# A change to a kernel

A Trainium2 kernel in raw Bass. Each change is traced through the code before it is run; then its result is given, and at the end why.

## The kernel

This version passes the check below. Parts that the changes do not touch are left out, as marked.

~~~python
from contextlib import ExitStack
import concourse.bass as bass
from concourse import mybir
F32 = mybir.dt.float32
F32R = mybir.dt.float32r
BF16 = mybir.dt.bfloat16
ALU = mybir.AluOpType
ACT = mybir.ActivationFunctionType
AX_X = mybir.AxisListType.X
P = 128
ROUND = 12582912.0
def adaln_ffn_program(
    nc: bass.Bass,
    x: bass.AP,
    x_t: bass.AP,
    cond_t: bass.AP,
    style_w: bass.AP,
    style_b: bass.AP,
    mod_w: bass.AP,
    mod_bias: bass.AP,
    w1_t: bass.AP,
    conv_w: bass.AP,
# ... lines 23 to 34 left out
):
    TOKENS, C = x.shape
    BATCHES = cond_t.shape[1]
    SEQ = TOKENS // BATCHES
    HID = w1_t.shape[2]
    RANK = dec_b.shape[2]
    CK = C // P
    HC = HID // P
    GT = 512
    GROUPS = TOKENS // GT
    GB = GT // SEQ
    TT = GT // P
    KP = 32
    WN = HID * C
    GAIN = float(P) ** -0.5
    POOL_MUL = 4
    DVE_MUL = HC - POOL_MUL
    with ExitStack() as ctx:
        def sb(name, shape, dt=F32):
            return ctx.enter_context(nc.sbuf_tensor(name, shape, dt))
        def pb(name, shape):
            return ctx.enter_context(nc.psum_tensor(name, shape, F32))
        def sem(name):
            return ctx.enter_context(nc.semaphore(name))
        xs = sb("xs", [P, GROUPS * TT * C])
        xs_t = xs[:, :].rearrange("p (g n) -> p g n", g=GROUPS)
        decw_s = xs[:, 0:RANK * C].rearrange("p (k c) -> p k c", k=RANK)
        cond_s = sb("cond_s", [P, BATCHES])
# ... lines 63 to 116 left out
        raw = {
            "w1": hid[:, 0:4, :].rearrange("p a b -> p (a b)"),
            "w2": hid[:, 4:8, :].rearrange("p a b -> p (a b)"),
            "fc": gelu[:, 1, 0:4, :].rearrange("p a b -> p (a b)"),
            "proj": gelu[:, 1, 4:8, :].rearrange("p a b -> p (a b)"),
        }
# ... lines 123 to 151 left out
        y_psum = sem("y_psum")
        y_scaled = sem("y_scaled")
        y_clipped = sem("y_clipped")
        y_maxed = sem("y_maxed")
# ... lines 156 to 173 left out
        hq_ready = sem("hq_ready")
        w2_psum = sem("w2_psum")
        x1_ready = sem("x1_ready")
        x1_kept = sem("x1_kept")
# ... lines 178 to 180 left out
        z_psum = sem("z_psum")
        z_biased = sem("z_biased")
        z_high = sem("z_high")
        z_split = sem("z_split")
# ... lines 185 to 193 left out
        def wait_past(eng, s, n):
            if not isinstance(n, int) or n > 0:
                eng.wait_ge(s, n)
        def num(g):
            j, s = g
            return s if isinstance(j, int) and j == 0 else 2 * j + s
        def half_of(g):
            j, s = g
            return s // 2 if isinstance(j, int) and j == 0 else j + s // 2
        def schedule(eng, step, first_loop=3):
            last_loop = first_loop + (GROUPS - 1 - first_loop) // 2 * 2
            first = first_loop % 2
            for i in range(-1, first_loop):
                step(0, i)
            with eng.Fori(first_loop // 2, last_loop // 2) as j:
                step(j, first)
                step(j, first + 1)
            for i in range(last_loop, GROUPS + 2):
                step(0, i)
        def stages(j, s):
            def at(d):
                if isinstance(j, int) and not 0 <= s + d < GROUPS:
                    return None
                return (j, s + d)
            return at(1), at(0), at(-1), at(-2)
        block = ctx.enter_context(nc.Block())
        @block.sync
        def _(sp):
            sp.dma_start(cond_s[:, :], cond_t).then_inc(ld_style, 16)
            sp.dma_start(stylew_s, style_w).then_inc(ld_style, 16)
            sp.dma_start(styleb_s[:, :], style_b).then_inc(ld_style, 16)
            sp.dma_start(modw_s[:, :, :], mod_w).then_inc(ld_mod, 16)
            sp.dma_start(bias_s[:, :], mod_bias.to_broadcast([P, C])).then_inc(ld_mod, 16)
            sp.dma_start(xt_in[:, 0, :, :], x_t[:, :, 0:GT]).then_inc(ld_xt[0], 16)
            sp.dma_start(raw["w1"], w1_t.rearrange("p a b -> p (a b)")).then_inc(ld_w["w1"], 16)
            sp.dma_start(raw["w2"], w2_t.rearrange("p a b -> p (a b)")).then_inc(ld_w["w2"], 16)
            sp.dma_start(convw_s[:, :, :], conv_w).then_inc(ld_conv, 16)
            sp.dma_start(convb_s[:, :], conv_b).then_inc(ld_conv, 16)
            sp.dma_start(xt_in[:, 1, :, :], x_t[:, :, GT:2 * GT]).then_inc(ld_xt[1], 16)
            sp.dma_start(decw_s, dec_w).then_inc(ld_dec, 16)
            sp.dma_start(decb_s[:, :, :], dec_b).then_inc(ld_dec, 16)
            sp.dma_start(declw_s, dec_last_w).then_inc(ld_dec, 16)
            sp.dma_start(declb_s[:, :], dec_last_b).then_inc(ld_dec, 16)
            sp.dma_start(raw["fc"], fc_t.rearrange("p a b -> p (a b)")).then_inc(ld_w["fc"], 16)
            sp.dma_start(raw["proj"], proj_t.rearrange("p a b -> p (a b)")).then_inc(ld_w["proj"], 16)
            sp.dma_start(v_s, v_t).then_inc(ld_ln, 16)
            sp.dma_start(lnw_s[:, :], ln_w).then_inc(ld_ln, 16)
            sp.dma_start(lnb_s[:, :], ln_b).then_inc(ld_ln, 16)
            sp.wait_ge(u_ready, 9)
            for g in range(GROUPS):
                sp.dma_start(xs_t[:, g, :].rearrange("p (t c) -> p t c", t=TT),
                             x[g * GT:(g + 1) * GT, :].rearrange("(t p) c -> p t c", p=P)).then_inc(ld_x, 16)
            def step(j, s):
                _, b, _, e = stages(j, s)
                if b is not None and not (isinstance(j, int) and s + 2 >= GROUPS):
                    g = num(b)
                    sp.wait_ge(xm_ready, CK * g + CK)
                    sp.dma_start(xt_in[:, s % 2, :, :], x_t[:, :, bass.ds(g * GT + 2 * GT, GT)])\
                      .then_inc(ld_xt[s % 2], 16)
                if e is not None:
                    g = num(e)
                    sp.wait_ge(out_ready, TT * g + TT)
                    sp.dma_start(out[bass.ds(g * GT, GT), :].rearrange("(t p) c -> p t c", p=P),
                                 xs[:, bass.ds(g * TT * C, TT * C)].rearrange("p (t c) -> p t c", t=TT))\
                      .then_inc(stored, 16)
            schedule(sp, step, first_loop=2)
            sp.wait_ge(stored, 16 * GROUPS)
        @block.gpsimd
        def _(pool):
# ... lines 263 to 270 left out
            def modulate(g):
# ... lines 272 to 282 left out
                nc.gpsimd.tensor_copy(
                    sel[:, :].rearrange("p (b t) -> p b t", b=GB),
                    ident2[:, bass.ds(n * GB, GB)].unsqueeze(2).broadcast_to([P, GB, SEQ])).then_inc(sel_ready, 1)
            def inverse_root(g, t):
                pool.wait_ge(ln_step, 4 * (TT * num(g) + t) + 4)
                nc.gpsimd.tensor_tensor(rstd[:, t:t + 1], ln_stat[:, 3, t:t + 1], minus_half[:, :], ALU.pow)\
                  .then_inc(rstd_ready, 1)
            def add_squares(g, chunks):
                n = num(g)
                total = square_sum[:, g[1] % 2, :]
                for c in chunks:
                    pool.wait_ge(square_done, HC * n + c + 1)
                    if c == 1:
                        wait_past(pool, proj_psum, TT * (n - 1))
                        nc.gpsimd.tensor_tensor(total, square[:, 0, :], square[:, 1, :], ALU.add)\
                          .then_inc(square_added, 1)
                    else:
                        pool.wait_ge(square_added, (HC - 1) * n + c - 1)
                        nc.gpsimd.tensor_tensor(total, total, square[:, c % 4, :], ALU.add)\
                          .then_inc(square_added, 1)
            def step(j, s):
                a, b, d, e = stages(j, s)
                if a is not None:
                    modulate(a)
                if d is not None:
                    n = num(d)
                    pool.wait_ge(l1_tables, 2)
                    for t in range(TT):
                        pool.wait_ge(x1_ready, TT * n + t + 1)
                        nc.gpsimd.tensor_tensor(xs[:, bass.ds(n * TT * C + t * C, C)], x1[:, t, :], lnb_proj[:, :],
                                                ALU.add).then_inc(x1_kept, 1)
                if e is not None:
                    inverse_root(e, 0)
                if d is not None:
                    add_squares(d, range(1, HC // 2))
                if e is not None:
                    inverse_root(e, 1)
                if b is not None:
                    n = num(b)
                    pool.wait_ge(scale_ready, n + 1)
                    for c in range(DVE_MUL, HC):
                        nc.gpsimd.tensor_tensor(hid[:, c, :], hid[:, c, :], scale_b[:, :], ALU.mult)\
                          .then_inc(mul_pool, 1)
                if e is not None:
                    inverse_root(e, 2)
                if d is not None:
                    add_squares(d, range(HC // 2, HC))
                if e is not None:
                    inverse_root(e, 3)
            schedule(pool, step)
        @block.scalar
        def _(act):
            act.wait_ge(setup_dve, 4)
            nc.scalar.activation(demod_b[:, 0, 0:C], demod_b[:, 1, 0:C], ACT.Sqrt).then_inc(setup_act, 1)
            for n, name in enumerate(raw):
                act.wait_ge(ld_w[name], 16)
                nc.scalar.activation(hq[:, 0:4, :].rearrange("p a b -> p (a b)"), raw[name], ACT.Abs,
                                     accum_out=wsum[:, n:n + 1]).then_inc(wsum_ready, 1)
                act.wait_ge(wsum_ready, n + 1)
            def centre_tap(n, c):
                act.wait_ge(h_psum, HC * n + c + 1)
                wait_past(act, hq_ready, HC // 2 * n)
                act.wait_ge(ld_conv, 32)
                nc.scalar.activation(hid[:, c, :], hbank[c % 4][:, :], ACT.Identity, bias=convb_s[:, c:c + 1],
                                     scale=convw_s[:, c, 1:2]).then_inc(tap1_done, 1)
            def silu(n, c):
                act.wait_ge(conv_done, HC * n + c + 1)
                nc.scalar.activation(hid[:, c, :], hid[:, c, :], ACT.Silu).then_inc(silu_done, 1)
            def take_demod(g, u):
                n = num(g)
                act.wait_ge(demod_psum, 2 * n + u + 1)
                wait_past(act, y_scaled, 2 * n)
                if isinstance(n, int) and n == 0:
                    act.wait_ge(setup_dve, 12)
                nc.scalar.activation(demod_b[:, u, :], gbank[0][:, :], ACT.Copy).then_inc(demod_ready, 1)
            def gelu_chunk(g, c):
                n, p = num(g), g[1] % 2
                act.wait_ge(f_psum, HC * n + c + 1)
                if c == 0:
                    act.wait_ge(l1_tables, 2)
                    wait_past(act, proj_psum, TT * (n - 1))
                nc.scalar.activation(gelu[:, p, c, :], hbank[c % 4][:, :], ACT.Gelu).then_inc(gelu_done, 1)
            def square_chunk(g, c):
                n, p = num(g), g[1] % 2
                act.wait_ge(gelu_done, HC * n + c + 1)
                if c >= 4:
                    act.wait_ge(square_added, (HC - 1) * n + max(c - 4, 1))
                else:
                    wait_past(act, square_added, (HC - 1) * n)
                nc.scalar.activation(square[:, c % 4, :], gelu[:, p, c, :], ACT.Square).then_inc(square_done, 1)
            def gelus(g, chunks):
                for c in chunks:
                    gelu_chunk(g, c)
                    if c > chunks[0]:
                        square_chunk(g, c - 1)
                square_chunk(g, chunks[-1])
            def step(j, s):
                a, b, d, e = stages(j, s)
                if b is not None:
                    n = num(b)
                    if isinstance(n, int) and n == 0:
                        act.wait_ge(wquant_step, 6)
                for c in range(HC):
                    if b is not None:
                        centre_tap(n, c)
                        if c >= 2:
                            silu(n, c - 2)
                    if c == 5 and d is not None:
                        m = num(d)
                        for k in range(CK):
                            act.wait_ge(x1t_psum, 2 * m + k + 1)
                            wait_past(act, z_psum, m)
                            nc.scalar.activation(x1_t[:, k, :], gbank[k][:, :], ACT.Copy).then_inc(x1t_ready, 1)
                if b is not None:
                    silu(n, HC - 2)
                    silu(n, HC - 1)
                if a is not None:
                    take_demod(a, 0)
                    take_demod(a, 1)
                if d is not None:
                    gelus(d, range(0, HC // 2))
                if b is not None:
                    act.wait_ge(u_copied, 9)
                    wait_past(act, z_psum, n)
                    for k in range(CK):
                        nc.scalar.activation(
                            u_g[:, k, :, :, :],
                            u_all[:, k, bass.ds(n * GB, GB), :].unsqueeze(2).broadcast_to([P, GB, P // KP, KP]),
                            ACT.Copy).then_inc(u_taken, 1)
                    act.wait_ge(scale_psum, n + 1)
                    wait_past(act, hq_ready, HC // 2 * n)
                    nc.scalar.activation(scale_b[:, :], gbank[0][:, :], ACT.Copy).then_inc(scale_ready, 1)
                if d is not None:
                    gelus(d, range(HC // 2, HC))
                if a is not None:
                    m = num(a)
                    for k in range(CK):
                        act.wait_ge(xqt_psum, 2 * m + k + 1)
                        wait_past(act, h_psum, HC * m)
                        nc.scalar.activation(xq_hi[:, k, :], gbank[k][:, :], ACT.Copy).then_inc(xq_hi_ready, 1)
            schedule(act, step)
        @block.vector
        def _(dve):
            dve.wait_ge(setup_pe, 1)
            for k in range(CK):
                nc.vector.tensor_scalar(style[:, k, :], hbank[0][:, k * BATCHES:(k + 1) * BATCHES], GAIN,
                                        styleb_s[:, k:k + 1], ALU.mult, ALU.add).then_inc(setup_dve, 1)
            style_sq = u_g[:, :, 0:2, :, :].rearrange("p k b q r -> p k (b q r)")[:, :, 0:2 * BATCHES]
            mod_sq = x1_t[:, :, 0:C]
            dve.wait_ge(ld_mod, 32)
            nc.vector.tensor_tensor(mod_sq, modw_s[:, :, :], modw_s[:, :, :], ALU.mult).then_inc(wscale_step, 1)
            dve.wait_ge(setup_dve, 2)
            nc.vector.tensor_tensor(style_sq[:, :, 0:BATCHES], style[:, :, :], style[:, :, :], ALU.mult)\
              .then_inc(wscale_step, 1)
            nc.vector.tensor_tensor(style_sq[:, :, BATCHES:2 * BATCHES], style[:, :, :], style[:, :, :], ALU.mult)\
              .then_inc(setup_dve, 1)
            dve.wait_ge(setup_pe, 2)
            ssum, root, t1, t2 = demod_b[:, 1, 0:C], demod_b[:, 0, 0:C], demod_b[:, 1, C:2 * C], demod_b[:, 0, C:2 * C]
            nc.vector.tensor_scalar(ssum, hbank[1][:, 0:C], 1e-8, None, ALU.add).then_inc(setup_dve, 1)
            dve.wait_ge(consts_ready, 6)
            nc.vector.tensor_tensor(ident2[:, :], ident[:, 0:BATCHES], ident[:, BATCHES:2 * BATCHES], ALU.add)\
              .then_inc(setup_dve, 1)
            dve.wait_ge(setup_act, 1)
            nc.vector.reciprocal(t1, root).then_inc(setup_dve, 1)
            dve.wait_ge(setup_dve, 6)
            nc.vector.tensor_tensor(t1, t1, ssum, ALU.mult).then_inc(setup_dve, 1)
            dve.wait_ge(setup_dve, 7)
            nc.vector.tensor_tensor(t1, t1, root, ALU.add).then_inc(setup_dve, 1)
# ... lines 451 to 464 left out
            def weight_scale(n):
                done = 5 + 4 * n
                dve.wait_ge(wtotal_ready, n + 1)
                nc.vector.tensor_scalar(wstat[:, n, 0:1], hbank[2 + n % 2][:, 0:1], 1.0 / WN, None, ALU.mult)\
                  .then_inc(wscale_step, 1)
                dve.wait_ge(wscale_step, done + 1)
                if n < 2:
                    nc.vector.tensor_scalar(wstat[:, n, 1:2], wstat[:, n, 0:1], 1e-5, None, ALU.max)\
                      .then_inc(wscale_step, 1)
                else:
                    nc.vector.tensor_scalar(wstat[:, n, 1:2], wstat[:, n, 0:1], 1e-6, None, ALU.add)\
                      .then_inc(wscale_step, 1)
                dve.wait_ge(wscale_step, done + 2)
                nc.vector.reciprocal(wstat[:, n, 2:3], wstat[:, n, 1:2]).then_inc(wscale_step, 1)
                dve.wait_ge(wscale_step, done + 3)
                nc.vector.reciprocal(wstat[:, n, 3:4], wstat[:, n, 2:3]).then_inc(wscale_step, 1)
                dve.wait_ge(wscale_step, done + 4)
            def ternary(n, name, to):
                w = raw[name]
                nc.vector.tensor_scalar(w, w, wstat[:, n, 2:3], ROUND, ALU.mult, ALU.add).then_inc(wquant_step, 1)
                dve.wait_ge(wquant_step, 3 * n + 1)
                nc.vector.tensor_scalar(w, w, -ROUND, 1.0, ALU.add, ALU.min).then_inc(wquant_step, 1)
                dve.wait_ge(wquant_step, 3 * n + 2)
                nc.vector.tensor_scalar(to, w, -1.0, None, ALU.max).then_inc(wquant_step, 1)
            def l1_setup():
# ... lines 490 to 504 left out
                weight_scale(2)
                ternary(2, "fc", raw["fc"])
                weight_scale(3)
                ternary(3, "proj", raw["proj"])
# ... lines 509 to 525 left out
                nc.vector.tensor_copy(lnb_proj[:, :], hbank[3][:, C:2 * C]).then_inc(l1_tables, 1)
            def demodulate(g, u):
                n = num(g)
                dve.wait_ge(y_psum, 2 * n + u + 1)
                dve.wait_ge(demod_ready, 2 * n + u + 1)
                wait_past(dve, xqt_psum, 2 * n)
                nc.vector.tensor_tensor(y[:, 2 * u:2 * u + 2, :].rearrange("p t c -> p (t c)"), gbank[1][:, :],
                                        demod_b[:, u, :], ALU.mult).then_inc(y_scaled, 1)
            def clip(g):
                n = num(g)
                dve.wait_ge(y_scaled, 2 * n + 2)
                nc.vector.tensor_scalar(y[:, :, :], y[:, :, :], 256.0, -256.0, ALU.min, ALU.max)\
                  .then_inc(y_clipped, 1)
                dve.wait_ge(y_clipped, n + 1)
                nc.vector.tensor_reduce(y_stat[:, 0, :], y[:, :, :], AX_X, ALU.max,
                                        apply_absolute_value=True).then_inc(y_maxed, 1)
# ... lines 542 to 563 left out
            def low_parts(g):
                n = num(g)
                for k in range(CK):
                    dve.wait_ge(xq_hi_ready, 2 * n + k + 1)
                    wait_past(dve, h_psum, HC * n)
                    nc.vector.tensor_tensor(xq_lo[:, k, :], gbank[k][:, :], xq_hi[:, k, :].bitcast(F32),
                                            ALU.subtract).then_inc(xq_lo_ready, 1)
            def tap0(n, c):
                dve.wait_ge(tap1_done, HC * n + c + 1)
                h = hbank[c % 4][:, :].rearrange("p (b t) -> p b t", b=GB)
                o = hid[:, c, :].rearrange("p (b t) -> p b t", b=GB)
                nc.vector.scalar_tensor_tensor(out=o[:, :, 1:SEQ], in0=h[:, :, 0:SEQ - 1], scalar=convw_s[:, c, 0:1],
                                               in1=o[:, :, 1:SEQ], op0=ALU.mult, op1=ALU.add).then_inc(tap0_done, 1)
            def tap2(n, c):
                dve.wait_ge(tap0_done, HC * n + c + 1)
                h = hbank[c % 4][:, :].rearrange("p (b t) -> p b t", b=GB)
                o = hid[:, c, :].rearrange("p (b t) -> p b t", b=GB)
                nc.vector.scalar_tensor_tensor(out=o[:, :, 0:SEQ - 1], in0=h[:, :, 1:SEQ], scalar=convw_s[:, c, 2:3],
                                               in1=o[:, :, 0:SEQ - 1], op0=ALU.mult, op1=ALU.add)\
                  .then_inc(conv_done, 1)
            def hidden_max(g):
                n = num(g)
                dve.wait_ge(silu_done, HC * n + HC)
                wait_past(dve, max_t_psum, n)
                nc.vector.tensor_reduce(hid_max[:, :], hid[:, :, :].rearrange("p c t -> p t c"), AX_X, ALU.max,
                                        apply_absolute_value=True).then_inc(hid_maxed, 1)
            def hidden_scale(g):
                n = num(g)
                dve.wait_ge(max_t_psum, n + 1)
                wait_past(dve, scale_psum, n)
                nc.vector.tensor_reduce(h_stat[:, 0, :], gbank[0][:, :].rearrange("p (t q) -> p t q", t=TT), AX_X,
                                        ALU.max).then_inc(h_scale, 1)
                dve.wait_ge(h_scale, 6 * n + 1)
                nc.vector.tensor_scalar(h_stat[:, 1, :], h_stat[:, 0, :], 1e-5, None, ALU.max).then_inc(h_scale, 1)
                dve.wait_ge(h_scale, 6 * n + 2)
                nc.vector.reciprocal(h_stat[:, 2, :], h_stat[:, 1, :]).then_inc(h_scale, 1)
                dve.wait_ge(h_scale, 6 * n + 3)
                nc.vector.tensor_scalar(h_stat[:, 3, :], h_stat[:, 2, :], 127.0, None, ALU.mult).then_inc(h_scale, 1)
                dve.wait_ge(h_scale, 6 * n + 4)
                nc.vector.reciprocal(h_stat[:, 4, :], h_stat[:, 3, :]).then_inc(h_scale, 1)
                dve.wait_ge(h_scale, 6 * n + 5)
                nc.vector.tensor_scalar(h_back[:, :], h_stat[:, 4, :], wstat[:, 1, 3:4], None, ALU.mult)\
                  .then_inc(h_scale, 1)
            def hidden_quantise(g):
                n = num(g)
                def rounded(c):
                    if c < DVE_MUL:
                        dve.wait_ge(mul_dve, DVE_MUL // 2 * n + c // 2 + 1)
                    else:
                        dve.wait_ge(mul_pool, POOL_MUL * n + c - DVE_MUL + 2)
                    nc.vector.tensor_scalar(hq[:, c:c + 2, :], hid[:, c:c + 2, :], ROUND, -ROUND, ALU.add, ALU.add)\
                      .then_inc(hq_ready, 1)
                dve.wait_ge(scale_ready, n + 1)
                wait_past(dve, w2_psum, 2 * n)
                for c in range(0, DVE_MUL, 2):
                    nc.vector.tensor_tensor(hid[:, c:c + 2, :], hid[:, c:c + 2, :],
                                            scale_b[:, :].unsqueeze(1).broadcast_to([P, 2, GT]), ALU.mult)\
                      .then_inc(mul_dve, 1)
                for c in range(0, HC, 2):
                    rounded(c)
            def residual(g):
                n = num(g)
                dve.wait_ge(h_scale, 6 * n + 6)
                dve.wait_ge(ld_x, 16 * GROUPS)
                for t in range(TT):
                    dve.wait_ge(w2_psum, 2 * n + t // 2 + 1)
                    wait_past(dve, x1t_psum, 2 * n)
                    wait_past(dve, x1_kept, TT * n)
                    nc.vector.scalar_tensor_tensor(
                        out=x1[:, t, :], in0=gbank[t // 2][:, (t % 2) * C:(t % 2 + 1) * C], scalar=h_back[:, t:t + 1],
                        in1=xs[:, bass.ds(n * TT * C + t * C, C)], op0=ALU.mult, op1=ALU.add).then_inc(x1_ready, 1)
            def split_z(g, part):
                n = num(g)
                if part == 0:
                    dve.wait_ge(z_psum, n + 1)
                    dve.wait_ge(u_copied, 9)
                    nc.vector.tensor_tensor(z[:, :].rearrange("p (b t) -> p b t", b=GB),
                                            gbank[1][:, :].rearrange("p (b t) -> p b t", b=GB),
                                            u_last[:, bass.ds(n * GB, GB)].unsqueeze(2).broadcast_to([P, GB, SEQ]),
                                            ALU.add).then_inc(z_biased, 1)
                if part == 1:
                    dve.wait_ge(z_biased, n + 1)
                    wait_past(dve, f_psum, HC * n)
                    nc.vector.tensor_copy(z_parts[:, :], z[:, :]).then_inc(z_high, 1)
                if part == 2:
                    dve.wait_ge(z_high, n + 1)
                    nc.vector.tensor_tensor(z_parts[64:128, :], z[64:128, :], z_parts[64:128, :].bitcast(F32),
                                            ALU.subtract).then_inc(z_split, 1)
            def ln_tile(g, t):
                n = num(g)
                at = 4 * TT * n + 4 * t
                pj = pbank[t % 2]
                dve.wait_ge(proj_psum, TT * n + t + 1)
                nc.vector.tensor_scalar(ln_stat[:, 0, t:t + 1], pj[:, C:C + 1], -1.0 / HID, None, ALU.mult)\
                  .then_inc(ln_step, 1)
                dve.wait_ge(ln_step, at + 1)
                nc.vector.tensor_tensor(ln_stat[:, 1, t:t + 1], ln_stat[:, 0, t:t + 1], ln_stat[:, 0, t:t + 1],
                                        ALU.mult).then_inc(ln_step, 1)
                wait_past(dve, out_ready, TT * n + max(t - 1, 0))
                dve.wait_ge(ln_step, at + 2)
                nc.vector.scalar_tensor_tensor(out=ln_stat[:, 2, t:t + 1], in0=pj[:, C + 1:C + 2], scalar=1.0 / HID,
                                               in1=ln_stat[:, 1, t:t + 1], op0=ALU.mult, op1=ALU.subtract)\
                  .then_inc(ln_step, 1)
                dve.wait_ge(ln_step, at + 3)
                nc.vector.tensor_scalar(ln_stat[:, 3, t:t + 1], ln_stat[:, 2, t:t + 1], 0.0, 1e-5, ALU.max, ALU.add)\
                  .then_inc(ln_step, 1)
                nc.vector.scalar_tensor_tensor(out=centred[:, t % 2, :], in0=wst_colsum[:, :],
                                               scalar=ln_stat[:, 0, t:t + 1], in1=pj[:, 0:C], op0=ALU.mult,
                                               op1=ALU.add).then_inc(proj_centred, 1)
            def finish_tile(g, t):
                n = num(g)
                dve.wait_ge(rstd_ready, TT * n + t + 1)
                dve.wait_ge(proj_centred, TT * n + t + 1)
                dve.wait_ge(x1_kept, TT * n + t + 1)
                xo = xs[:, bass.ds(n * TT * C + t * C, C)]
                nc.vector.scalar_tensor_tensor(out=xo, in0=centred[:, t % 2, :], scalar=rstd[:, t:t + 1], in1=xo,
                                               op0=ALU.mult, op1=ALU.add).then_inc(out_ready, 1)
            def step(j, s):
                a, b, d, e = stages(j, s)
                if isinstance(j, int) and s == 0:
                    l1_setup()
                if b is not None:
                    tap0(num(b), 0)
                for c in range(HC):
                    if b is not None:
                        if c + 1 < HC:
                            tap0(num(b), c + 1)
                        tap2(num(b), c)
                    if d is not None and c == 2:
                        residual(d)
                    if d is not None and 5 <= c:
                        split_z(d, c - 5)
                if e is not None:
                    ln_tile(e, 0)
                if a is not None:
                    demodulate(a, 0)
                if b is not None:
                    hidden_max(b)
                if a is not None:
                    demodulate(a, 1)
                if e is not None:
                    finish_tile(e, 0)
                if a is not None:
                    clip(a)
                if b is not None:
                    hidden_scale(b)
                if a is not None:
                    quantise(a)
                if e is not None:
                    ln_tile(e, 1)
                if b is not None:
                    hidden_quantise(b)
                if e is not None:
                    finish_tile(e, 1)
                    ln_tile(e, 2)
                if a is not None:
                    low_parts(a)
                if e is not None:
                    finish_tile(e, 2)
                    ln_tile(e, 3)
                if e is not None:
                    finish_tile(e, 3)
            weight_scale(0)
            ternary(0, "w1", w1q[:, :, :].rearrange("p a b -> p (a b)"))
            weight_scale(1)
            ternary(1, "w2", w2q[:, :, :].rearrange("p a b -> p (a b)"))
            schedule(dve, step)
        @block.tensor
        def _(pe):
            pe.wait_ge(ld_style, 48)
            for k in range(CK):
                mm = nc.tensor.matmul(hbank[0][:, k * BATCHES:(k + 1) * BATCHES], stylew_s[:, k * P:(k + 1) * P],
                                      cond_s[:, :], start=True, stop=True)
            mm.then_inc(setup_pe, 1)
            pe.wait_ge(setup_dve, 3)
            pe.wait_ge(wscale_step, 2)
            style_sq = u_g[:, :, 0:2, :, :].rearrange("p k b q r -> p k (b q r)")[:, :, 0:2 * BATCHES]
            for k in range(CK):
                mm = nc.tensor.matmul(
                    hbank[1][:, 0:C],
                    style_sq[:, k, :],
                    x1_t[:, k, 0:C], start=(k == 0), stop=(k == CK - 1))
            mm.then_inc(setup_pe, 1)
            def weight_total(n):
                pe.wait_ge(wsum_ready, n + 1)
                pe.wait_ge(consts_ready, 6)
                if n >= 2:
                    pe.wait_ge(wscale_step, 5 + 4 * (n - 2) + 1)
                nc.tensor.matmul(hbank[2 + n % 2][:, 0:1], ones[:, :], wsum[:, n:n + 1], start=True, stop=True)\
                  .then_inc(wtotal_ready, 1)
            def l1_setup():
                pe.wait_ge(ld_dec, 64)
                unit = 0
                for k in range(CK):
                    for r in range(0, RANK, 8):
                        m = min(8, RANK - r)
                        if unit >= 2:
                            pe.wait_ge(u_copied, unit - 1)
                        for q in range(m):
                            mm = nc.tensor.matmul(hbank[unit % 2][:, q * BATCHES:(q + 1) * BATCHES],
                                                  decw_s[:, r + q, k * P:(k + 1) * P], cond_s[:, :],
                                                  start=True, stop=True)
                        mm.then_inc(u_ready, 1)
                        unit += 1
                nc.tensor.matmul(gbank[1][:, 0:BATCHES], declw_s, cond_s[:, :], start=True, stop=True)\
                  .then_inc(u_ready, 1)
                weight_total(2)
                weight_total(3)
                pe.wait_ge(ld_ln, 48)
                pe.wait_ge(wquant_step, 9)
                fc = raw["fc"].rearrange("p (k n) -> p k n", k=CK)
                for m in range(2):
                    for k in range(CK):
                        mm = nc.tensor.matmul(pbank[m][:, :], v_s[:, k, :], fc[:, k, m * 512:(m + 1) * 512],
                                              start=(k == 0), stop=(k == CK - 1))
                    mm.then_inc(g_ready, 1)
                pe.wait_ge(wquant_step, 12 + HC)
                for c in range(HC):
                    nc.tensor.matmul(hbank[3][:, 0:C], ones[:, :], wst[:, c, 0:C], start=(c == 0), stop=(c == HC - 1))
                for c in range(HC):
                    mm = nc.tensor.matmul(hbank[3][:, C:2 * C], lnb_s[:, c:c + 1].broadcast_to([P, P]),
                                          raw["proj"][:, c * C:(c + 1) * C], start=(c == 0), stop=(c == HC - 1))
                mm.then_inc(lnsum_ready, 1)
            def modulated(g, u):
                n = num(g)
                pe.wait_ge(sel_ready, n + 1)
                if isinstance(n, int) and n == 0:
                    pe.wait_ge(setup_dve, 12)
                if u == 0:
                    wait_past(pe, x1t_ready, 2 * (n - 1))
                    wait_past(pe, xq_lo_ready, 2 * n)
                else:
                    pe.wait_ge(demod_ready, 2 * n + 1)
                for h in range(2):
                    t = 2 * u + h
                    pick = sel[:, t * P:(t + 1) * P]
                    mm = nc.tensor.matmul(gbank[0][:, h * C:(h + 1) * C], pick, demod_parts[:, :],
                                          start=True, stop=True)
                mm.then_inc(demod_psum, 1)
                pe.wait_ge(xm_ready, CK * n + CK)
                if u == 0:
                    wait_past(pe, x1t_ready, 2 * (n - 1))
                    wait_past(pe, xq_lo_ready, 2 * n)
                    wait_past(pe, z_biased, n - 1)
                else:
                    pe.wait_ge(y_scaled, 2 * n + 1)
                for h in range(2):
                    t = 2 * u + h
                    pick = sel[:, t * P:(t + 1) * P]
                    o = gbank[1][:, h * C:(h + 1) * C]
                    for k in range(CK):
                        nc.tensor.matmul(o, xm[:, k, t * P:(t + 1) * P], modw_s[:, k, :], start=(k == 0),
                                         stop=False)
                    mm = nc.tensor.matmul(o, pick, bias_parts[:, :], start=False, stop=True)
                mm.then_inc(y_psum, 1)
            def transpose_xq(g):
                n = num(g)
                pe.wait_ge(xq_ready, TT * n + TT)
                for k in range(CK):
                    if k == 0:
                        wait_past(pe, demod_ready, 2 * n + 2)
                        wait_past(pe, scale_ready, n)
                    else:
                        pe.wait_ge(y_scaled, 2 * n + 2)
                    for t in range(TT):
                        mm = nc.tensor.transpose(gbank[k][:, t * P:(t + 1) * P], y[:, t, k * P:(k + 1) * P],
                                                 ident[:, :])
                    mm.then_inc(xqt_psum, 1)
            def hidden(g, c, after_gelu):
                n = num(g)
                if c == 0:
                    pe.wait_ge(xq_lo_ready, 2 * n + 2)
                    if isinstance(n, int) and n == 0:
                        pe.wait_ge(wquant_step, 3)
                        pe.wait_ge(l1_tables, 2)
                if c >= 4:
                    pe.wait_ge(conv_done, HC * n + c - 3)
                else:
                    wait_past(pe, conv_done, HC * (n - 1) + c + 5)
                    if after_gelu:
                        wait_past(pe, gelu_done, HC * (n - 2) + c + 5)
                parts = [(q, k) for q in (xq_hi, xq_lo) for k in range(CK)]
                for m, (q, k) in enumerate(parts):
                    mm = nc.tensor.matmul(hbank[c % 4][:, :], w1q[:, k, c * P:(c + 1) * P], q[:, k, :],
                                          start=(m == 0), stop=(m == len(parts) - 1))
                mm.then_inc(h_psum, 1)
            def transpose_max(g):
                n = num(g)
                pe.wait_ge(hid_maxed, n + 1)
                wait_past(pe, demod_ready, 2 * (n + 1) + 2 if not isinstance(n, int) or n + 1 < GROUPS else 0)
                wait_past(pe, xq_lo_ready, 2 * n + 2)
                wait_past(pe, x1t_ready, 2 * n)
                for t in range(TT):
                    mm = nc.tensor.transpose(gbank[0][:, t * P:(t + 1) * P], hid_max[:, t * P:(t + 1) * P],
                                             ident[:, :])
                mm.then_inc(max_t_psum, 1)
            def spread_scale(g):
                n = num(g)
                pe.wait_ge(h_scale, 6 * n + 4)
                for t in range(TT):
                    mm = nc.tensor.matmul(gbank[0][:, t * P:(t + 1) * P], h_stat[:, 3, t:t + 1].broadcast_to([P, P]),
                                          ident[:, :], start=True, stop=True)
                mm.then_inc(scale_psum, 1)
            def second(g, u):
                n = num(g)
                if u == 0:
                    if isinstance(n, int) and n == 0:
                        pe.wait_ge(wquant_step, 6)
                    pe.wait_ge(hq_ready, HC // 2 * (n + 1))
                    pe.wait_ge(scale_ready, n + 1)
                    wait_past(pe, z_biased, n)
                    if not isinstance(n, int) or n + 1 < GROUPS:
                        pe.wait_ge(xq_lo_ready, 2 * (n + 1) + 2)
                for h in range(2):
                    t = 2 * u + h
                    for c in range(HC):
                        mm = nc.tensor.matmul(gbank[u][:, h * C:(h + 1) * C], hq[:, c, t * P:(t + 1) * P],
                                              w2q[:, c, :], start=(c == 0), stop=(c == HC - 1))
                mm.then_inc(w2_psum, 1)
            def transpose_x1(g):
                n = num(g)
                pe.wait_ge(x1_ready, TT * n + TT)
                for k in range(CK):
                    for t in range(TT):
                        mm = nc.tensor.transpose(gbank[k][:, t * P:(t + 1) * P], x1[:, t, k * P:(k + 1) * P],
                                                 ident[:, :])
                    mm.then_inc(x1t_psum, 1)
            def low_rank(g):
                n = num(g)
                pe.wait_ge(x1t_ready, 2 * n + 2)
                pe.wait_ge(u_taken, 2 * n + 2)
                for b in range(GB):
                    for k in range(CK):
                        mm = nc.tensor.matmul(gbank[1][:, b * SEQ:(b + 1) * SEQ],
                                              u_g[:, k, b, :, :].rearrange("p q r -> p (q r)"),
                                              x1_t[:, k, b * SEQ:(b + 1) * SEQ], start=(k == 0), stop=(k == CK - 1))
                mm.then_inc(z_psum, 1)
            def fc(g, chunks, after_conv):
                n = num(g)
                if isinstance(n, int) and n == 0:
                    pe.wait_ge(wquant_step, 12 + HC + 6)
                for c in chunks:
                    if c == 0:
                        pe.wait_ge(z_split, n + 1)
                    if c >= 4:
                        pe.wait_ge(gelu_done, HC * n + c - 3)
                    elif after_conv:
                        pe.wait_ge(conv_done, HC * (n + 1) + c + 5)
                    else:
                        wait_past(pe, gelu_done, HC * (n - 1) + c + 5)
                        wait_past(pe, conv_done, HC * n + c + 5)
                    nc.tensor.matmul(hbank[c % 4][:, :], g_parts[:, c * P:(c + 1) * P], z_parts[:, :], start=True,
                                     stop=True).then_inc(f_psum, 1)
            def project(g, t, chunks):
                n, p = num(g), g[1] % 2
                pj = pbank[t % 2]
                for c in chunks:
                    if c == 0:
                        pe.wait_ge(gelu_done, HC * n + HC)
                        if isinstance(n, int) and n == 0 and t == 0:
                            pe.wait_ge(wquant_step, 12 + HC + 6)
                        wait_past(pe, proj_centred, TT * n + max(t - 1, 0))
                        wait_past(pe, ln_step, 4 * (TT * n + max(t - 1, 0)))
                    nc.tensor.matmul(pj[:, 0:C + 1], gelu[:, p, c, t * P:(t + 1) * P], wst[:, c, :],
                                     start=(c == 0), stop=(c == HC - 1))
                if HC - 1 in chunks:
                    pe.wait_ge(square_added, (HC - 1) * n + HC - 1)
                    nc.tensor.matmul(pj[:, C + 1:C + 2], square_sum[:, p, t * P:(t + 1) * P], ones[:, 0:1], start=True,
                                     stop=True).then_inc(proj_psum, 1)
            def step(j, s):
                a, b, d, e = stages(j, s)
                if isinstance(j, int) and s == 0:
                    l1_setup()
                for c in range(HC):
                    if b is not None:
                        hidden(b, c, not isinstance(j, int) or s >= 2)
                    if d is not None and c < 2:
                        second(d, c)
                    if e is not None:
                        project(e, 0, [c])
                    if d is not None and c == 3:
                        transpose_x1(d)
                    if d is not None and c == 5:
                        low_rank(d)
                if a is not None:
                    modulated(a, 0)
                    modulated(a, 1)
                if e is not None:
                    project(e, 1, range(0, 4))
                if d is not None:
                    fc(d, range(0, 4), b is not None)
                if e is not None:
                    project(e, 1, range(4, HC))
                if b is not None:
                    transpose_max(b)
                if e is not None:
                    project(e, 2, range(0, 3))
                if b is not None:
                    spread_scale(b)
                for c in range(4, HC):
                    if d is not None:
                        fc(d, [c], b is not None)
                    if e is not None:
                        project(e, 2, [c - 1] if c < HC - 1 else [c - 1, c])
                if a is not None:
                    transpose_xq(a)
                if e is not None:
                    project(e, 3, range(HC))
            weight_total(0)
            weight_total(1)
            schedule(pe, step)
def _layout(i):
    import numpy as np
    def rows(a):
        a = np.asarray(a)
        return np.ascontiguousarray(a.reshape(a.shape[0] // 128, 128, -1).transpose(1, 0, 2))
    x = np.asarray(i["x"])
    b, s, c = x.shape
    x = np.ascontiguousarray(x.reshape(b * s, c))
    rank = i["L1_cond_V"].shape[0]
    dec_w = np.asarray(i["L1_cond_W_dec"]).reshape(-1, c + 1, rank)
    dec_b = np.asarray(i["L1_cond_b_dec"]).reshape(c + 1, rank)
    def quarters(a):
        a = np.asarray(a)
        padded = np.zeros((*a.shape[:-1], 32), a.dtype)
        padded[..., :rank] = a
        return np.ascontiguousarray(np.tile(padded, (1,) * (a.ndim - 1) + (4,)))
    def column(a):
        return np.ascontiguousarray(np.asarray(a).reshape(-1, 128).T)
    return {
        "x": x,
        "x_t": rows(x.T),
        "cond_t": np.ascontiguousarray(np.asarray(i["cond_512"]).T),
        "style_w": np.ascontiguousarray(np.asarray(i["L0_cond_affine_w"]).T),
        "style_b": column(i["L0_cond_affine_b"]),
# ... lines 999 to 1014 left out
def kernel(**inputs):
# ... lines 1016 to 1021 left out
    for name, a in _layout(inputs).items():
        arrays[f"in_{name}"] = a
        args[name] = nc.dram_tensor(f"in_{name}", a.shape, _mybir.dt.from_np(a.dtype), kind="ExternalInput").ap()
    shape = _np.asarray(inputs["x"]).shape
    args["out"] = nc.dram_tensor("out", (shape[0] * shape[1], shape[2]), F32, kind="ExternalOutput").ap()
# ... lines 1027 to 1030 left out
~~~

## The check

Each version is built for the chip and then run in the instruction-level simulator with its race detector on. The run must end, and the outputs must be finite and agree with the reference within bounds. A version can fail by a data race, a semaphore race, a deadlock, NaN or inf, wrong values, a read of memory that it has not written, or a refusal by the build. The simulator fills memory that was never written with NaN and refuses most reads of bytes that still belong to an earlier tile.

## Change 1, to the kernel above

~~~diff
--- before.py
+++ after.py
@@ -313,10 +313,6 @@
                                                 ALU.add).then_inc(x1_kept, 1)
                 if e is not None:
                     inverse_root(e, 0)
-                if d is not None:
-                    add_squares(d, range(1, HC // 2))
-                if e is not None:
-                    inverse_root(e, 1)
                 if b is not None:
                     n = num(b)
                     pool.wait_ge(scale_ready, n + 1)
@@ -324,11 +320,17 @@
                         nc.gpsimd.tensor_tensor(hid[:, c, :], hid[:, c, :], scale_b[:, :], ALU.mult)\
                           .then_inc(mul_pool, 1)
                 if e is not None:
+                    inverse_root(e, 1)
+                if d is not None:
+                    add_squares(d, range(1, 3))
+                if e is not None:
                     inverse_root(e, 2)
                 if d is not None:
-                    add_squares(d, range(HC // 2, HC))
+                    add_squares(d, range(3, HC - 2))
                 if e is not None:
                     inverse_root(e, 3)
+                if d is not None:
+                    add_squares(d, range(HC - 2, HC))
             schedule(pool, step)
         @block.scalar
         def _(act):
@@ -387,7 +389,9 @@
                         centre_tap(n, c)
                         if c >= 2:
                             silu(n, c - 2)
-                    if c == 5 and d is not None:
+                    if c == 5 and a is not None:
+                        take_demod(a, 0)
+                    if c == 3 and d is not None:
                         m = num(d)
                         for k in range(CK):
                             act.wait_ge(x1t_psum, 2 * m + k + 1)
@@ -397,10 +401,7 @@
                     silu(n, HC - 2)
                     silu(n, HC - 1)
                 if a is not None:
-                    take_demod(a, 0)
                     take_demod(a, 1)
-                if d is not None:
-                    gelus(d, range(0, HC // 2))
                 if b is not None:
                     act.wait_ge(u_copied, 9)
                     wait_past(act, z_psum, n)
@@ -413,13 +414,15 @@
                     wait_past(act, hq_ready, HC // 2 * n)
                     nc.scalar.activation(scale_b[:, :], gbank[0][:, :], ACT.Copy).then_inc(scale_ready, 1)
                 if d is not None:
-                    gelus(d, range(HC // 2, HC))
+                    gelus(d, range(0, HC // 2))
                 if a is not None:
                     m = num(a)
                     for k in range(CK):
                         act.wait_ge(xqt_psum, 2 * m + k + 1)
                         wait_past(act, h_psum, HC * m)
                         nc.scalar.activation(xq_hi[:, k, :], gbank[k][:, :], ACT.Copy).then_inc(xq_hi_ready, 1)
+                if d is not None:
+                    gelus(d, range(HC // 2, HC))
             schedule(act, step)
         @block.vector
         def _(dve):
@@ -621,12 +624,12 @@
                       .then_inc(mul_dve, 1)
                 for c in range(0, HC, 2):
                     rounded(c)
-            def residual(g):
+            def residual(g, u):
                 n = num(g)
                 dve.wait_ge(h_scale, 6 * n + 6)
                 dve.wait_ge(ld_x, 16 * GROUPS)
-                for t in range(TT):
-                    dve.wait_ge(w2_psum, 2 * n + t // 2 + 1)
+                for t in range(2 * u, 2 * u + 2):
+                    dve.wait_ge(w2_psum, 2 * n + u + 1)
                     wait_past(dve, x1t_psum, 2 * n)
                     wait_past(dve, x1_kept, TT * n)
                     nc.vector.scalar_tensor_tensor(
@@ -689,39 +692,36 @@
                         if c + 1 < HC:
                             tap0(num(b), c + 1)
                         tap2(num(b), c)
-                    if d is not None and c == 2:
-                        residual(d)
-                    if d is not None and 5 <= c:
-                        split_z(d, c - 5)
-                if e is not None:
-                    ln_tile(e, 0)
+                    if c < 2 and d is not None:
+                        residual(d, c)
+                    if c == 5 and a is not None:
+                        demodulate(a, 0)
                 if a is not None:
-                    demodulate(a, 0)
+                    demodulate(a, 1)
                 if b is not None:
                     hidden_max(b)
-                if a is not None:
-                    demodulate(a, 1)
-                if e is not None:
-                    finish_tile(e, 0)
-                if a is not None:
-                    clip(a)
+                if d is not None:
+                    for part in range(3):
+                        split_z(d, part)
                 if b is not None:
                     hidden_scale(b)
                 if a is not None:
+                    clip(a)
                     quantise(a)
                 if e is not None:
-                    ln_tile(e, 1)
+                    ln_tile(e, 0)
                 if b is not None:
                     hidden_quantise(b)
                 if e is not None:
-                    finish_tile(e, 1)
-                    ln_tile(e, 2)
+                    finish_tile(e, 0)
+                    ln_tile(e, 1)
                 if a is not None:
                     low_parts(a)
                 if e is not None:
+                    finish_tile(e, 1)
+                    ln_tile(e, 2)
                     finish_tile(e, 2)
                     ln_tile(e, 3)
-                if e is not None:
                     finish_tile(e, 3)
             weight_scale(0)
             ternary(0, "w1", w1q[:, :, :].rearrange("p a b -> p (a b)"))
@@ -934,41 +934,44 @@
                 a, b, d, e = stages(j, s)
                 if isinstance(j, int) and s == 0:
                     l1_setup()
+                place = [0]
+                def fill(n):
+                    if e is not None:
+                        for m in range(place[0], place[0] + n):
+                            project(e, m // HC, [m % HC])
+                    place[0] += n
                 for c in range(HC):
                     if b is not None:
                         hidden(b, c, not isinstance(j, int) or s >= 2)
-                    if d is not None and c < 2:
+                    if c < 2 and d is not None:
                         second(d, c)
-                    if e is not None:
-                        project(e, 0, [c])
-                    if d is not None and c == 3:
+                    if c == 3 and d is not None:
                         transpose_x1(d)
-                    if d is not None and c == 5:
-                        low_rank(d)
+                    if c in (4, 6):
+                        fill(1)
+                    if c == 5 and a is not None:
+                        modulated(a, 0)
                 if a is not None:
-                    modulated(a, 0)
                     modulated(a, 1)
-                if e is not None:
-                    project(e, 1, range(0, 4))
+                fill(3)
                 if d is not None:
-                    fc(d, range(0, 4), b is not None)
-                if e is not None:
-                    project(e, 1, range(4, HC))
+                    low_rank(d)
                 if b is not None:
                     transpose_max(b)
-                if e is not None:
-                    project(e, 2, range(0, 3))
+                fill(4)
                 if b is not None:
                     spread_scale(b)
+                for c in range(4):
+                    if d is not None:
+                        fc(d, [c], b is not None)
+                    fill(2)
+                if a is not None:
+                    transpose_xq(a)
                 for c in range(4, HC):
                     if d is not None:
                         fc(d, [c], b is not None)
-                    if e is not None:
-                        project(e, 2, [c - 1] if c < HC - 1 else [c - 1, c])
-                if a is not None:
-                    transpose_xq(a)
-                if e is not None:
-                    project(e, 3, range(HC))
+                    fill(2)
+                fill(TT * HC - place[0])
             weight_total(0)
             weight_total(1)
             schedule(pe, step)
~~~

### Trace

1. The diff, hunk by hunk.
 - Pool `step`: the `mul_pool` multiply moves ahead of all `add_squares`. `inverse_root(e, 1)` follows it, and the squares are cut into 1..2, 3..5 and 6..7 (`square`, `square_sum`, `rstd`).
 - ScalarE: `take_demod(a, 0)` moves to c == 5 and the x1_t copy from c == 5 to c == 3. Both gelu halves move later, behind `scale_b` and behind the `xq_hi` copies.
 - VectorE: `residual(g, u)` is split over c = 0 and 1. `demodulate(a, 0)` moves to c == 5, and `split_z` moves behind `demodulate(a, 1)` and `hidden_max`. The LN tiles move later.
 - TensorE: a `fill` counter issues `project` pieces. `modulated(a, 0)` moves to c == 5, and `low_rank(d)` moves from c == 5 to behind `modulated(a, 1)`. `fc` moves behind `spread_scale`, and `transpose_xq` between the fc halves. The gbank 0 and 1 order changes. The bodies of `modulated`, `low_rank` and `split_z` are not touched.

2. Pool. In step i, a = i+1, b = i, d = i-1, e = i-2. The square counts are c = 1, 2 / 3, 4, 5 / 6, 7, seven in all, and in order. `pool.wait_ge(square_added, (HC - 1) * n + c - 1)` at c = 3 asks for 7n + 2, which c = 1 and 2 supply. The multiply waits `scale_ready, n + 1`. ScalarE now issues `scale_b` before any gelu of d, so the multiply does not depend on squares that Pool adds later. The counts close.

3. VectorE `residual`. For u = 0, t covers 0 and 1 with `w2_psum` at 2n + 1; for u = 1, t covers 2 and 3 with 2n + 2. The old `t // 2 + 1` gives the same values. TensorE issues second(d,0) after hidden chunk 0 and second(d,1) after chunk 1. Neither chunk needs a conv result from the current group at c < 4, so residual at c = 0 and 1 can be served. Four increments of `x1_ready` still precede `transpose_x1`, which waits for `TT * n + TT`. This closes.

4. Does the x1_t copy at c == 3 wait on something that ScalarE issues later? It waits `x1t_psum, 2 * m + k + 1`, from `transpose_x1`, issued after hidden chunk 3. Hidden 3 needs `conv_done` of the previous group only, and residual needs taps 0 to 2 from VectorE, whose centre taps 0 to 2 are already issued on ScalarE. VectorE residual(d,1) follows tap2(1), so no later centre tap is required. The overwrite of x1_t is guarded by `wait_past(act, z_psum, m)`, the previous low_rank. Closed.

5. Step 0 on the banks (b = 0, a = 1, d and e absent). modulated(1, 0) waits `xq_lo_ready, 2 * n` = 2, met by low_parts(0) in step -1. Its `wait_past(pe, x1t_ready, 2 * (n - 1))` and `wait_past(pe, z_biased, n - 1)` are both 0 and emit nothing. ScalarE's take_demod(1,0) at c == 5 waits `demod_psum` 3, whose producer follows hidden 5. Hidden 5 needs `conv_done` 2, which comes from taps already issued. VectorE at c = 5 first runs tap0(6), which needs centre tap 6, issued after take_demod(1,0); that in turn needs only TensorE. demodulate(1,0) then frees `y_scaled` 3 for modulated(1,1). No cycle arises in step 0.

6. The rest of step 0 on gbank 0: transpose_max(0) waits `demod_ready` 4, spread_scale waits `h_scale` 4, after VectorE reads the maxima, and transpose_xq(1) waits `scale_ready` 1. Each overwrite follows the reader's increment. The Trainium skill's PSUM page says two engines on one bank and quadrant at once collide, so these waits are what keep the bank safe, and they all hold here.

7. Step 1 (a = 2, b = 1, d = 0, e absent). It is reached in the unrolled part, `for i in range(-1, first_loop)`, with j = 0 and num equal to s. The loads of groups 0 and 1 and the schedule's first loop at 3 imply at least four groups, so a = 2 exists. TensorE order is now: hidden 0, second(0,0), hidden 1, second(0,1), hidden 2, hidden 3, transpose_x1(0), hidden 4, fill (empty), hidden 5, modulated(2,0), hidden 6, hidden 7, modulated(2,1), low_rank(0).

8. modulated(2,0) values. The first part waits `x1t_ready` 2 * (2 - 1) = 2, given by the ScalarE copy at c == 3, and `xq_lo_ready` 4, given by low_parts(1) in step 0. The demod matmuls run. Before the y matmuls comes
 `wait_past(pe, z_biased, n - 1)`
 with n = 2, so TensorE waits for `z_biased` >= 1. Who makes it 1?

9. The increment is `.then_inc(z_biased, 1)` in `split_z` part 0, once per group. Its own part 1 waits `z_biased, n + 1`, so the count is exactly the groups finished. Group 0's increment needs `dve.wait_ge(z_psum, n + 1)` = 1, and `z_psum` is incremented by the last matmul of `low_rank(0)`. That call now stands in the same TensorE stream after `modulated(a, 1)`. The skill's TensorE page lets the engine pull only weight loads ahead; matmuls keep program order, and a wait blocks the stream in any case. TensorE therefore waits for a value that its own later instruction must first enable.

10. Could another path supply it? `split_z(d, part)` has one call site, and in step 0 d is absent, so `z_biased` is 0 on entry to step 1. VectorE in step 1 also stops at demodulate(2,0), which waits `y_psum` 5, issued behind the blocked wait; its split_z(0,0) is further down. ScalarE passes take_demod(2,0), then stops at centre tap 6 for lack of `h_psum`. Nothing breaks the ring. In the old order low_rank(0) stood at c == 5, ahead of modulated(2,0), so the same wait was met.

11. Remaining places, briefly. `fill` totals: 1 + 1 + 3 + 4 + 8 + 8 = 25, then 32 - 25 = 7, which completes the four project tiles. The later gelu and project order is reached only past the stop. No new operand, engine or buffer appears that a build rule would refuse.

12. Weighing. Steps -1 and 0 show no unordered access, and step 1 stops on every schedule, at the `z_biased` wait in modulated(2,0). Left-out lines (`modulate`, `quantise`, `l1_setup`) do not add a call of `split_z`, whose only call site is the printed VectorE step. The forecast is a hang, met in step 1 before any output is stored.

Verdict before the run: it deadlocks (chance of passing: 2 in 100).

### Result

The version deadlocked.

~~~text
DeadlockException: Deadlock detected!
simulate(): machine quiescent with 47 timeline(s) still parked — deadlock:
  core 0 I-1837: parked on SemWait { wait: SyncWait { sync_type: semaphore, id: 141, ant_name: Some("tap1_done"), wait_mode: sem_ge_imm, wait_value: Some(15), wait_reg: None }, receive_overhead_ns: 7 }
  core 0 I-215: parked on SemWait { wait: SyncWait { sync_type: semaphore, id: 149, ant_name: Some("scale_ready"), wait_mode: sem_ge_imm, wait_value: Some(2), wait_reg: None }, receive_overhead_ns: 35 }
  core 0 I-3395: parked on SemWait { wait: SyncWait { sync_type: semaphore, id: 160, ant_name: Some("z_biased"), wait_mode: sem_ge_imm, wait_value: Some(1), wait_reg: None }, receive_overhead_ns: 29 }
[cut]
~~~

## Trying a fix

Steps 8 to 10 found it: I-3395 is `modulated(2, 0)` wanting `z_biased` 1; DVE's `tap1_done` 15 and I-215's `scale_ready` 2 follow; the list is cut. The repair must count groups before d there and make the later `low_rank(d)` await both `demodulate` reads of `gbank[1]`.

~~~diff
--- before.py
+++ after.py
@@ -805,5 +805,5 @@
                     wait_past(pe, x1t_ready, 2 * (n - 1))
                     wait_past(pe, xq_lo_ready, 2 * n)
-                    wait_past(pe, z_biased, n - 1)
+                    wait_past(pe, z_biased, n - 2)
                 else:
                     pe.wait_ge(y_scaled, 2 * n + 1)
@@ -893,4 +893,6 @@
                 pe.wait_ge(x1t_ready, 2 * n + 2)
                 pe.wait_ge(u_taken, 2 * n + 2)
+                if not isinstance(n, int) or n + 2 < GROUPS:
+                    pe.wait_ge(y_scaled, 2 * (n + 2) + 2)
                 for b in range(GB):
                     for k in range(CK):
~~~

With a = d + 2, `n - 2` covers every z written before `modulated(a, 0)`, and `y_scaled` 2a + 2 frees `gbank[1]` for `low_rank(d)`. VectorE issues `demodulate(a, 1)` ahead of `split_z`, so the new wait closes no ring. `transpose_xq` is covered through `z_split` in `fc`. The bound `n + 2 < GROUPS` spares the tail. The risk left is a hidden wait in `modulate` or `quantise`, or a ring among the moved gelu and project pieces; a pass is likely. Chance of passing: 86 in 100.

The patched version passed the check.

The pass confirms that the two edits together remove the hang; no run tested either alone, and the patched version was not run on a chip. The patch cures the fault. `z_biased` at `n - 2` repeats what `second(d, 0)` already awaited, so it adds no order. `low_rank(d)` gives up overlap with reads of the bank it overwrites. The change's order is kept, and the check met no other fault.

## Why change 1 failed

The deciding rule is from the code: a wait cannot be met if the increment it needs depends, directly or through another engine, on an instruction behind it in its own stream. Before the change, `low_rank(d)` at `c == 5` preceded `modulated(a, 0)`, so the `z_biased` wait both could be met and kept z in `gbank[1]` until it was read. A chip would hang too: the Trainium skill's "Debugging Trainium Hangs" page lists unsatisfiable semaphore waits as a cause (not run).

The trace in hindsight. Steps 8 and 9 decided it, and the message confirms the value 1.

Step 10 is false: "VectorE in step 1 also stops at demodulate(2,0)". `tap0(num(b), c + 1)` precedes it, so VectorE stops at `tap0(1, 6)`.

Step 4 is false: "Hidden 3 needs `conv_done` of the previous group only". With `after_gelu` it also waits for `gelu_done` HC * (n - 2) + 8.

Step 5 is false: "that in turn needs only TensorE". `take_demod(1, 0)` also waits for `y_scaled` 2, already met in step -1.

Step 11 passed over the moved `low_rank(0)`, which overwrites `gbank[1]` with no wait for `demodulate(2, 1)`; the patched version adds it. Step 7 inferred the number of groups from the loads and the first loop at 3, because the input shape is not printed; the parked `z_biased` wait confirms that group 2 exists.

To carry over. When a change moves a producer later, or a wait earlier, in one engine's stream, check each wait that the producer now follows for a value that needs this producer's own increment, and recheck who reads the bank it overwrites.
